# A change to a kernel

A Trainium2 kernel in raw Bass. Each change is traced through the code before it is run; then its result is given, and at the end why.

## The inputs

From the reference program:

~~~python
kernel_name = 'mk_prb_d1_jaxref_r4_3f738c'
~~~

The reference program's inputs, by name, type and shape:

~~~text
L0_attn_hidden_states: float32 [2, 1024, 1024]
L0_attn_q_weight: float32 [1024, 1024]
L0_attn_q_scale: float32 [1024]
L0_attn_k_weight: float32 [256, 1024]
L0_attn_k_scale: float32 [256]
L0_attn_v_weight: float32 [256, 1024]
L0_attn_v_scale: float32 [256]
L0_attn_o_weight: float32 [1024, 1024]
L0_attn_o_scale: float32 [1024]
L0_ffn_gate_w: int32 [1024, 3584]
L0_ffn_gate_z: int32 [8, 3584]
L0_ffn_gate_s: float32 [8, 3584]
L0_ffn_up_w: int32 [1024, 3584]
L0_ffn_up_z: int32 [8, 3584]
L0_ffn_up_s: float32 [8, 3584]
L0_ffn_down_w: int32 [3584, 1024]
L0_ffn_down_z: int32 [28, 1024]
L0_ffn_down_s: float32 [28, 1024]
~~~

## The kernel

This version passes the check below. Parts that the changes do not touch are left out, as marked.

~~~python
import concourse.bass as bass
from concourse import mybir
from contextlib import ExitStack
P = 128
T, H = 2048, 1024
S = 1024
KT = H // P
I = 3584
IT = I // P
PAIRS = IT // 2
D = 32
FQ, FK = 8, 2
NC = T // 512
# ... lines 14 to 73 left out
    def inc(self, ins):
        self.n += 1
        return ins.then_inc(self.sem, 1)
# ... lines 77 to 82 left out
def layer_kernel(nc, x, wq, sq, wk, sk, wv, sv, wo, so, gw, gz, gs, uw, uz, us, dw, dz, ds, out, zscr, wscr, yscr, kscr, vscr, rscr, xscr):
# ... lines 84 to 87 left out
    add, sub, mult, amin, amax, iseq = ALU.add, ALU.subtract, ALU.mult, ALU.min, ALU.max, ALU.is_equal
    ctx = ExitStack()
    with ctx:
# ... lines 91 to 113 left out
        clamped = view(zone_b, 62, 512)
        rv2 = view(zone_b, 64, 1024).rearrange("p (n c) -> p n c", n=2)
        def output(p):
            return rv2[:, p, :] if p < 2 else outs[:, p % 3, :]
# ... lines 118 to 129 left out
        ones = zone_d[:, 80:112]
        dcp = zone_d[:, 112:144].rearrange("p (n c) -> p n c", n=2)
        woT = view(zone_b, 20, 4096, f16).rearrange("p (k c) -> p k c", k=FQ)
        woraw = [view(zone_b, kb, 1024) for kb in (0, 8, 44, 48, 52, 12, 44, 8)]
        wosg = view(zone_b, 16, 1024, f16).rearrange("p (n c) -> p n c", n=2)
        yo2 = view(zone_b, 0, 1024).rearrange("p (n c) -> p n c", n=2)
        fino = view(zone_b, 4, 1024, i32).rearrange("p (n c) -> p n c", n=2)
        ro = view(zone_b, 36, 2048).rearrange("p (n c) -> p n c", n=4)
        snat = view(zone_b, 4, 1024)
        snat_g = snat[0:IT, :].rearrange("t (g c) -> t g c", g=KT)
        snat_u = snat[32:32 + IT, :].rearrange("t (g c) -> t g c", g=KT)
        snat_d = snat[64:64 + IT, :]
        hT = view(zone, 0, 28672, f16).rearrange("p (t h c) -> p t h c", t=IT, h=2)
        ring = view(zone, 112, 4096, f16).rearrange("p (n c) -> p n c", n=RING)
        sil = view(zone, 128, 2048).rearrange("p (n c) -> p n c", n=2)
        def x_half(hf):
            return xT[:, hf].rearrange("p h k t -> p (h k t)").bitcast(f32)
        znat = x_half(1)[0:IT, 0:3072].bitcast(i32)
        zf16 = x_half(1)[0:IT, 3072:4608].bitcast(f16)
        def sums(hf, oh):
            return x_half(hf)[:, 4096 * oh:4096 * oh + 4096].rearrange("p (o c) -> p o c", o=4)
        pairs = x_half(1).rearrange("p (j h c) -> p j h c", j=4, h=2)
        saved = xT[:, 1].rearrange("p h k t -> p (h k t)").rearrange("p (j c) -> p j c", j=4)
        def rows(hf, n):
            if hf == 0:
                return view(zone, 96 + 8 * (n % 2), 2048).rearrange("p (b c) -> p b c", b=4)
            return x_half(0)[:, 2048 * n:2048 * n + 2048].rearrange("p (b c) -> p b c", b=4)
        def turned(n):
            return view(zone, 88 + 4 * (n % 2), 1024).rearrange("p (b c) -> p b c", b=2)
        id32 = sb("id32", [P, P])
        id16 = sb("id16", [P, P], f16)
        zone_c = sb("zone_c", [P, 768])
        bn = zone_c[:, 0:NX * 12].rearrange("p (n c) -> p n c", n=NX)
        mask = zone_c[:, 256:768]
        mrow = zone_c[0:16, 0:256].bitcast(f16).rearrange("p (n h c) -> p n h c", n=2, h=2)
        tab = zone_c[:, 0:IT * 16].rearrange("p (t m g) -> p t m g", t=IT, m=2)
        dtab = zone_c[:, IT * 16:IT * 24].rearrange("p (t o) -> p t o", t=IT)
        cmx = zone_c[:, IT * 24:IT * 26].rearrange("p (t m) -> p t m", t=IT)
        sm = sb("sm", [P, 274])
        def cols(a, n):
            return sm[:, a:a + n]
        ssum, spar, cc = cols(0, 20), cols(20, 20), cols(40, 20)
        mv = cols(60, 32).rearrange("p (n c) -> p n c", n=NX)
        ve, sd_, rs, t4 = cols(92, 4), cols(96, 4), cols(100, 4), cols(104, 4)
        fl, mark = cols(108, NX), cols(124, NX)
        cm, cmr, fac, gam = cols(140, 3), cols(143, 3), cols(146, 3), cols(149, 1)
        pmx, pmr, pmr2 = (cols(190 + 28 * j, 28) for j in range(3))
        inv = view(zone_b, 12, 448).rearrange("p (t m g) -> p t m g", t=IT, m=2)
        dinv = view(zone_b, 12, 224).rearrange("p (t o) -> p t o", t=IT)
        few = zone_b[:, 12 * 256 + 448:12 * 256 + 896].bitcast(i32)
        flo = zone_b[:, 12 * 256 + 896:12 * 256 + 960]
        own = zone_b[:, 12 * 256 + 960:12 * 256 + 1024]
        diag = zone_b[0:2 * IT, 16 * 256:16 * 256 + 2 * IT]
        cmt = sm[0:2 * IT, 60:61]
        ps = ctx.enter_context(nc.psum_tensor("ps", [P, 8, 512], f32))
        def bank16(b):
            return ps[:, b, :].bitcast(f16)
        def turn_bank(i):
            return 2 if i in (1, 3) else 6
        def output_bank(n):
            return n % 4 if n < 12 else n % 6 if n < 36 else 3 + n % 3 if n < 46 else 6 + n % 2
        def output_before(n):
            same = [m for m in range(n) if output_bank(m) == output_bank(n)]
            return same[-1] if same else None
        def attention_bank(n):
            return n % 2 if n < 16 else 6 + n % 2
        names = """x_first0 x_first1 x_first2 x_first3 x_in1 x_in2 x_in3 w_in0 w_in1 w_in2 w_in3 w_in4 w_in5 w_in6 w_in7 par_in snat_in znat_in z_out ident sgn_done abs_done wT_pe wT_out wTv_out
            stat_ok std_ok norm_ok xc_ok h_ok l_ok xh_pe xl_pe xh_out xl_out xlv_out xh_in0 xh_in1 xl_in0 xl_in1 snat_pe z_ok cmx_ok cmt_pe dg_ok pmr_pe pmr_ok
# ... lines 198 to 204 stand in the diff
            y_out0 y_out1 y_out2 y_out3 wr_in0 wr_in1 wr_in2 wr_in3
            first_pe second_pe act_ok dve_ok hi_ok lo_ok add_ok half_ok mix_ok y_in0 y_in1 y_in2 y_in3 xr_in0 xr_in1 turn_pe turn_ok out_ok""".split()
        s = {n: sem(n) for n in names}
        WSRC = [(wq, i * P) for i in range(FQ)] + [(wk, i * P) for i in range(FK)] + [(wv, i * P) for i in range(FK)]
        NW = len(WSRC)
        QKV = [10, 11] + list(range(10))
        def channels(c, p):
            return QKV[p] if c < NC - 1 else ([10, 11, 8, 9] + list(range(8)))[p]
        def wait_sum(engine, u, j, hp):
            if by_vector(u, hp):
                engine.wait_ge(s["sumv_ok"], j + 1)
            elif u == UNITS - 1:
                engine.wait_ge(s["sum_ok"], duo_of(u, 0, 0) + j + 1)
            else:
                engine.wait_ge(s["sum_ok"], duo_of(u, j, hp) + 1)
        def by_dve(k):
            return k % 2 == 1 and k >= 7
        def wait_weights(engine, k):
            if by_dve(k):
                engine.wait_ge(s["wTv_out"], (k - 5) // 2)
            else:
                engine.wait_ge(s["wT_out"], k + 1 if k < 7 else k // 2 + 4)
        def wait_low_parts(engine, n):
            engine.wait_ge(s["xlv_out"], min(n, 2) if n < 4 else 3)
            if n >= 3:
                engine.wait_ge(s["xl_out"], 1 if n < 5 else n - 3)
        block = ctx.enter_context(nc.Block())
        @block.sync
        def _(sp):
            def load_x(c):
                for i in range(4 * c, 4 * c + 4):
                    load_tile(i)
            def load_tile(i):
                c, b, r0 = i // 4, i // 8, (i % 8) * P
                sp.dma_start(x_tile(i), quarters(x[b, r0:r0 + P, :])).then_inc(s[f"x_in{c}" if c else f"x_first{i}"], 16)
            def turn_tile(i):
                to = slice((i % 8) * P, (i % 8 + 1) * P)
                sp.wait_ge(s["h_ok"], i + 1)
                sp.dma_start_transpose(xT[:, i // 8, 0, :, to], hst[:, i % 2, :]).then_inc(s[f"xh_in{i % 2}"], 16)
                sp.wait_ge(s["l_ok"], i + 1)
                sp.dma_start_transpose(xT[:, i // 8, 1, :, to], lst[:, i % 2, :]).then_inc(s[f"xl_in{i % 2}"], 16)
            def load_w(k):
                if k >= 8:
                    sp.wait_ge(s["sgn_done"], k - 7)
                    sp.wait_ge(s["abs_done"], k - 7)
                src, w0 = WSRC[QKV[k]]
                sp.dma_start(wraw[:, k % 8, :], src[w0:w0 + P, :]).then_inc(s[f"w_in{k % 8}"], 16)
            load_x(0)
            for k in range(8):
                load_w(k)
            load_x(1)
            for k, (v, n, c0) in enumerate(((sq, FQ, 0), (sk, FK, 8), (sv, FK, 10), (so, FQ, 12))):
                sp.dma_start(spar[:, c0:c0 + n], v.rearrange("(t p) -> p t", p=P),
                             allow_slow_non_contiguous=True).then_inc(s["par_in"], 16)
            for k in range(8, NW):
                load_w(k)
            for m, zsrc in enumerate((gz, uz)):
                sp.dma_start(znat[:, m * 1024:(m + 1) * 1024].rearrange("t (g c) -> t g c", g=KT),
                             zsrc.rearrange("g (t c) -> t g c", c=P)).then_inc(s["znat_in"], 16)
            sp.dma_start(znat[:, 2048:3072], dz).then_inc(s["znat_in"], 16)
            for k, tiles in ((8, (10, 11, 14, 15)), (10, (8, 12))):
                sp.wait_ge(s["sgn_done"], k)
                sp.wait_ge(s["abs_done"], k)
                for i in tiles:
                    load_tile(i)
            turn_tile(4)
            sp.wait_ge(s["sgn_done"], NW)
            sp.wait_ge(s["abs_done"], NW)
# ... lines 273 to 293 left out
            def load_m(u):
                sp.wait_ge(s["mrow_ok"], u + 1)
# ... lines 296 to 303 left out
            def compact_sums(u):
                sp.wait_ge(s["evd_ok"], u + 1)
# ... lines 306 to 333 left out
            for j in range(4):
                sp.dma_start(xscr[j], saved[:, j, :]).then_inc(s["x_out"], 16)
# ... lines 336 to 340 left out
            def load_tables():
                sp.wait_ge(s["st_pe"], 32 * (UNITS - 2))
# ... lines 343 to 356 left out
            for e in range(STEPS):
                u, k = e // 16, e % 16
                if k == 0 and u + 3 < UNITS:
                    if u:
                        sp.wait_ge(s["st_pe"], 32 * u)
# ... lines 362 to 364 left out
                if u % 2 == 0 and k == 2 and u + 2 < UNITS:
                    if u:
                        sp.wait_ge(s["pv_pe"], round_of(u, 0))
# ... lines 368 to 378 left out
                if u == UNITS - 2 and k == 15:
                    sp.wait_ge(s["st_pe"], 32 * u + 32)
                    load_wo(0)
                    load_wo(1)
                if k == 14 and u + 3 < UNITS and u % 2 == 1:
                    sp.wait_ge(s["st_pe"], 32 * u + 32)
# ... lines 385 to 427 left out
            sp.wait_ge(s["pv_pe"], round_of(UNITS - 1, 5) + 1)
            wait_sum(sp, UNITS - 1, 2, 1)
            load_wo(2)
            sp.wait_ge(s["pv_pe"], round_of(UNITS - 1, 6) + 1)
# ... lines 432 to 438 left out
            for n in range(OUTPUTS):
# ... lines 440 to 451 left out
                elif n == 5:
                    sp.wait_ge(s["dn_pe"], ONES_ROUNDS)
                    load_wo(7)
                elif n == 12:
                    sp.wait_ge(s["wosgn_ok"], 5)
                    sp.wait_ge(s["woabs_ok"], 5)
                    load_block(0)
                    load_block(1)
                elif n == 18:
                    sp.wait_ge(s["ol_ok"], UNITS)
                    load_block(2)
                    load_block(3)
                elif n == 24:
                    for j in range(4):
                        sp.dma_start(saved[:, j, :], xscr[j]).then_inc(s["x_back"], 16)
                store_y(n)
            for j in range(4):
                sp.wait_ge(s[f"y_out{j}"], 16 * (OUTPUTS // 4))
            for k in range(RING, gu_block(0, IT - 1) + 1):
                load_block(k)
            for k in range(dn_block(0, 0, 0), dn_block(0, 0, 0) + RING):
                load_block(k)
            for oh in range(2):
                load_sums(0, oh)
            for k in range(dn_block(0, 0, 0) + RING, gu_block(1, 0) + RING):
                load_block(k)
            def turn_rows(j, n):
                sp.wait_ge(s["second_pe"], dn_visit(0, 1, IT - 1, 1) + 1)
                load_rows(0, n)
                load_rows(0, n + 1)
                load_block(gu_block(1, 2 * j + 2))
                load_block(gu_block(1, 2 * j + 3))
                store_rows(0, n)
                store_rows(0, n + 1)
                sp.wait_ge(s["out_ok"], 16 * (n + 2))
            turn_rows(TURNS[0], 0)
            turn_rows(TURNS[1], 2)
            for k in range(gu_block(1, 8), dn_block(1, 0, 0) + RING):
                load_block(k)
            for oh in range(2):
                load_sums(1, oh)
            for n in range(4):
                load_rows(1, n)
            for k in range(dn_block(1, 0, 0) + RING, 2 * HALF_BLOCKS):
                load_block(k)
            store_turned(0)
            store_turned(1)
            store_pair(2, 0)
            store_mixed(0)
            store_pair(2, 1)
            store_mixed(1)
            store_pair(3, 0)
            store_pair(3, 1)
            sp.wait_ge(s["out_ok"], 16 * (4 + 8))
        @block.gpsimd
        def _(pool):
            nc.gpsimd.memset(id32[:], 0.0).then_inc(s["ident"], 1)
            nc.gpsimd.memset(id16[:], 0.0).then_inc(s["ident"], 1)
            pool.wait_ge(s["ident"], 2)
            for m in (id32, id16):
                nc.gpsimd.affine_select(out=m[:], in_=m[:], compare_op=ALU.not_equal, fill=1.0, base=0,
                                        pattern=[[-1, P]], channel_multiplier=1).then_inc(s["ident"], 1)
            pool.wait_ge(s["cm_ok"], 1)
            nc.gpsimd.partition_all_reduce(cmr, cm, P, RMAX).then_inc(s["cmr_ok"], 1)
            def add_weights(n):
                t, m = n // 3, n % 3
                pool.wait_ge(s[f"preset{n % 4}"], 16 * (n // 4 + 1))
                if n >= 4:
                    pool.wait_ge(s[f"weights{n % 4}"], 16 * (n // 4))
                if m < 2:
                    src = (gw, uw)[m].rearrange("(g p) i -> p g i", p=P)[:, :, t * P:(t + 1) * P]
                    dst = wscr[t, m, :, :].rearrange("p (g c) -> p g c", g=KT)
# ... lines 524 to 533 stand in the diff
                if u == 0:
                    pool.wait_ge(s["x_out"], 64)
                    pool.wait_ge(s["qkv_pe"], 12 * NC)
                elif j == 0:
                    pool.wait_ge(s["quad_ok"], 16 * u)
                else:
                    pool.wait_ge(s["dn_pe"], ones_round(u - 1, j) + 1)
                nc.gpsimd.tensor_tensor(pairs[:, j, hp, :], prob[:, prob_slot(e), :], prob[:, prob_slot(e + 2), :], add).then_inc(s["sum_ok"], 1)
            def join_pairs(u):
                pool.wait_ge(s["sum_ok"], duo_of(u, 1, 1) + 1)
                nc.gpsimd.dma_start(pairs[:, 1, :, :], pairs[:, 0, :, :], accum_op=add, max_dma_last_dim=4096).then_inc(s["quad_ok"], 16)
            def divide(u):
                pool.wait_ge(s[f"rb_in{u % 2}"], 64 * (u // 2 + 1))
                nc.gpsimd.tensor_tensor(num[u % 3], num[u % 3], den[:, u % 2, :], mult).then_inc(s["mu_ok"], 1)
            def tail_of(u):
                pool.wait_ge(s["oh_ok"], u + 1)
                c0 = 512 * (u % 2)
                nc.gpsimd.tensor_tensor(qz[:, u // 2, 1, c0:c0 + 512], num[u % 3], qz[:, u // 2, 0, c0:c0 + 512], sub
                                        ).then_inc(s["ol_ok"], 1)
            for u in range(UNITS):
                for j in range(4):
                    for hp in range(2):
                        if not by_vector(u, hp):
                            add_pair(u, j, hp)
                    if j == 1 and joined(u):
                        join_pairs(u)
                    if u >= 2 and j == 1:
                        divide(u - 2)
                    if u >= 2 and j == 3:
                        tail_of(u - 2)
            for u in range(UNITS - 2, UNITS):
                divide(u)
                tail_of(u)
                for n in range(4) if u < UNITS - 1 else range(4, WEIGHTS_AHEAD):
                    add_weights(n)
            for j in range(4):
                pool.wait_ge(s[f"y_out{j}"], 16 * (OUTPUTS // 4))
            def split_hidden(hf, t):
                n = IT * hf + t
                pool.wait_ge(s["dve_ok"], gu_visit(hf, t, KT - 1) + 1)
                nc.gpsimd.tensor_copy(hT[:, t, 0, :], sil[:, t % 2, :]).then_inc(s["hi_ok"], 1)
                pool.wait_ge(s["hi_ok"], n + 1)
                nc.gpsimd.tensor_tensor(hT[:, t, 1, :], sil[:, t % 2, :], hT[:, t, 0, :], sub).then_inc(s["lo_ok"], 1)
            def add_attention(hf, oh, s2):
                pool.wait_ge(s["act_ok"], dn_visit(hf, oh, IT - 1, s2) + 1)
                pool.wait_ge(s[f"y_in{2 * hf + oh}"], 16)
                to = sums(hf, oh)[:, 2 * s2, :]
                nc.gpsimd.tensor_tensor(to, to, sil[:, s2, :], add).then_inc(s["add_ok"], 1)
            def mix_rows(hf, n):
                pool.wait_ge(s[f"xr_in{n % 2}"], 16 * (n // 2 + 1) if hf == 0 else 16 * 4)
                for b in (1, 3):
                    pool.wait_ge(s["half_ok"], 2 * (4 * hf + n) + (b + 1) // 2)
                    nc.gpsimd.tensor_tensor(rows(hf, n)[:, b, :], rows(hf, n)[:, b, :], turned(n)[:, b // 2, :], add).then_inc(s["mix_ok"], 1)
            for hf in range(HALVES):
                for t in range(IT):
                    if hf == 1 and t == 24:
                        pool.wait_ge(s["out_ok"], 16 * 4)
                    split_hidden(hf, t)
                    if hf == 0:
                        for n in range(WEIGHTS_AHEAD + 3 * t, min(WEIGHTS_AHEAD + 3 * t + 3, TILES)):
                            add_weights(n)
                    if hf == 1 and t % 2 == 1 and (t + 1) // 2 in TURNS:
                        n = 2 * TURNS.index((t + 1) // 2)
                        mix_rows(0, n)
                        mix_rows(0, n + 1)
                for oh in range(2):
                    for s2 in range(2):
                        add_attention(hf, oh, s2)
            mix_rows(1, 0)
            mix_rows(1, 1)
        @block.scalar
        def _(act):
# ... lines 606 to 659 left out
            def evac_output(c, p):
# ... lines 661 to 669 left out
                A(output(p), ps[:, output_bank(n), :], ACT.Copy, scale=cc[:, channels(c, p):channels(c, p) + 1]).then_inc(s["y_ok"], 1)
            def mask_output(c, p):
                n = 12 * c + p
                if n >= 1:
                    act.wait_ge(s["r_ok"], n)
                act.wait_ge(s["y_ok"], n + 1)
                A(mask, output(p), ACT.Abs, scale=0.0).then_inc(s["mask_ok"], 1)
            def head(c, p):
                f, b, s2 = channels(c, p), c // 2, c % 2
                act.wait_ge(s["r_ok"], 12 * c + p + 1)
# ... lines 680 to 683 left out
                A(z[:, f0, 0, s2 * 512:(s2 + 1) * 512], output(p), ACT.Copy, scale=fac[:, k:k + 1]).then_inc(s["h2_ok"], 1)
# ... lines 685 to 691 left out
            def exp_step(e):
                if e == 6:
                    act.wait_ge(s["kv_out"], 64)
                if e >= 8:
                    u, kt = (e - 8) // 16, (e - 8) % 16 // 2
                    act.wait_ge(s["pv_pe"], round_of(u, kt) + 1)
                    wait_sum(act, u, kt // 2, e % 2)
                for m in (2 * e, 2 * e + 1):
                    act.wait_ge(s["st_pe"], m + 1)
                    A(prob[:, prob_slot(e), m % 2 * 512:(m % 2 + 1) * 512], ps[:, 3 + m % 3, :], ACT.Exp,
                      scale=gam[:, 0:1]).then_inc(s["exp_ok"], 1)
            act.wait_ge(s["cm_ok"], 1)
            for c in range(NC):
                i = 4 * (c + 1)
                for p in range(12):
                    if (c, p) == (NC - 1, 11):
# ... lines 708 to 726 left out
                    if c + 1 < NC:
                        if p == 1:
                            deviation(c + 1)
                            if c + 2 == NC:
# ... lines 731 to 739 left out
                if c + 1 < NC:
                    head(c, 11)
            def evacuate_values(u):
                act.wait_ge(s["pv_pe"], round_of(u, 7) + 1)
                if u >= 3:
                    act.wait_ge(s["ol_ok"], u - 2)
                A(num[u % 3], ps[:, 6, :], ACT.Copy).then_inc(s["ev_ok"], 1)
            def evacuate_sums(u):
                act.wait_ge(s["dn_pe"], ONES_ROUNDS if u == UNITS - 1 else ones_before(u + 1))
                if u >= 2:
                    act.wait_ge(s["mu_ok"], u - 1)
                A(den[:, u % 2, :], ps[:, 7, :], ACT.Copy).then_inc(s["evd_ok"], 1)
# ... lines 752 to 768 left out
            evac_output(NC - 1, 11)
            for e in range(STEPS):
# ... lines 771 to 773 left out
                if e == 0:
                    mask_output(NC - 1, 11)
                elif e in (4, 7):
                    head(NC - 1, 10 + (e - 4) // 3)
# ... lines 778 to 798 left out
            act.wait_ge(s["tab_ok"], 1)
# ... lines 800 to 849 left out
        def _(dve):
            V = nc.vector
            ch = Tally(s["chain"])
            def settle():
                dve.wait_ge(s["chain"], ch.value())
# ... lines 855 to 863 left out
            def statistics(c):
                settle()
                for i in range(4 * c, 4 * c + 4):
                    ch.inc(V.bn_aggr(mv[:, i, :], bn[:, i, :]))
                settle()
# ... lines 869 to 872 left out
                settle()
                ch.inc(V.tensor_scalar(fl[:, b4], fl[:, b4], XS, None, mult))
            def inverse_deviation(c):
# ... lines 876 to 879 left out
                settle()
                ch.inc(V.tensor_tensor(t4, rs, rs, mult))
                settle()
                ch.inc(V.tensor_tensor(t4, t4, ve, mult))
                settle()
                ch.inc(V.tensor_scalar(t4, t4, -0.5, 1.5, mult, add))
                settle()
                ch.inc(V.tensor_tensor(rs, rs, t4, mult))
                settle()
            def normalise(tiles):
                for i in tiles:
                    j = i % 4
                    V.tensor_scalar(x_tile(i), x_tile(i), mv[:, i, 0:1], rs[:, j:j + 1], sub, mult
                                    ).then_inc(s["norm_ok"], 1)
                for i in tiles:
                    dve.wait_ge(s["norm_ok"], i + 1)
                    V.tensor_scalar(x_tile(i), x_tile(i), 64.0, -64.0, amin, amax).then_inc(s["xc_ok"], 1)
            def low(i):
                dve.wait_ge(s["h_ok"], i + 1)
                if i >= 6:
                    dve.wait_ge(s[f"xl_in{i % 2}"], 16 * ((i - 4) // 2))
                elif i >= 2:
                    dve.wait_ge(s["xl_pe"], i - 1)
                V.scalar_tensor_tensor(quarters(lst[:, i % 2, :]), x_tile(i), fl[:, i:i + 1], quarters(hst[:, i % 2, :]),
                                       mult, sub).then_inc(s["l_ok"], 1)
            for i in range(4):
                dve.wait_ge(s[f"x_first{i}"], 16)
                moments((i,))
            statistics(0)
            inverse_deviation(0)
            normalise((0, 1))
            normalise((2, 3))
            def place_low(i):
                dve.wait_ge(s["xl_pe"], i + 1)
                V.tensor_copy(xT[:, 0, 1, :, i * P:(i + 1) * P], bank16(turn_bank(i) + 1).rearrange("p (k c) -> p k c", k=KT)
                              ).then_inc(s["xlv_out"], 1)
            for i in range(3):
                low(i)
            place_low(0)
            low(3)
            place_low(1)
            place_low(3)
            for k in range(NW):
                magnitude(k)
            def place_weights(k):
                f = QKV[k]
                dve.wait_ge(s["wT_pe"], k + 1)
                V.tensor_copy(wT[:, :, f * P:(f + 1) * P], bank16(4 + k % 2).rearrange("p (k c) -> p k c", k=KT)
                              ).then_inc(s["wTv_out"], 1)
            dve.wait_ge(s["par_in"], 64)
            dve.wait_ge(s["abs_done"], NW)
            def channel_scales(a, b):
                ch.inc(V.tensor_scalar(cc[:, a:b], ssum[:, a:b], 1.0 / H, 1e-8, mult, amax))
                settle()
                ch.inc(V.tensor_tensor(cc[:, a:b], cc[:, a:b], spar[:, a:b], mult))
                settle()
                ch.inc(V.tensor_scalar(cc[:, a:b], cc[:, a:b], FMAX, -FMAX, amin, amax))
                settle()
            channel_scales(0, 12)
            ch.inc(V.tensor_scalar(cc[:, 0:12], cc[:, 0:12], 1.0 / XS, None, mult))
            settle()
            for j, (a, b) in enumerate(((0, 8), (8, 10), (10, 12))):
                ins = V.tensor_reduce(cm[:, j:j + 1], cc[:, a:b], AX, amax, apply_absolute_value=True)
                if j < 2:
                    ch.inc(ins)
                else:
                    ins.then_inc(s["cm_ok"], 1)
            dve.wait_ge(s["cmr_ok"], 1)
            ch.inc(V.tensor_scalar(cmr, cmr, 1e-30, None, amax))
            settle()
            ch.inc(V.reciprocal(fac, cmr))
            ch.inc(V.tensor_tensor(gam, cmr[:, 0:1], cmr[:, 1:2], mult))
            settle()
            ch.inc(V.tensor_scalar(gam, gam, (256.0 * 1024.0 / QB) ** 2 / float(D) ** 0.5, None, mult))
            V.tensor_scalar(fac, fac, QB / (256.0 * 1024.0), None, mult).then_inc(s["fac_ok"], 1)
            def negate_zeros():
                dve.wait_ge(s["znat_in"], 48)
                V.tensor_scalar(zf16, znat, -1.0, None, mult).then_inc(s["z_ok"], 1)
            def guard(y, r, f):
                ch.inc(V.tensor_scalar(r, y, 1e6, -1e6, amin, amax))
                ch.inc(V.tensor_scalar(f, y, 0.0, 0.0, mult, iseq))
# ... lines 961 to 979 stand in the diff
                dve.wait_ge(s["h2_ok"], 10 * c + p - 1)
                if (c, f) == (2, 9):
                    dve.wait_ge(s["xl_in0"], 96)
                    dve.wait_ge(s["xl_in1"], 96)
                z, f0, k = (qz, b * 8 + f, 0) if f < 8 else (kz, b * 2 + (f - 8), 1)
                V.scalar_tensor_tensor(z[:, f0, 1, s2 * 512:(s2 + 1) * 512], output(p), fac[:, k:k + 1],
                                       z[:, f0, 0, s2 * 512:(s2 + 1) * 512], mult, sub).then_inc(s["lq_ok"], 1)
            def row_max(i):
                u = i // 16
                if i % 16 == 0 and u >= 2:
                    dve.wait_ge(s["top_ok"], u - 1)
                for half in range(2):
                    dve.wait_ge(s["s_pe"], 2 * i + half + 1)
                    V.tensor_reduce(mxs[:, u % 2, half, i % 16:i % 16 + 1], ps[:, (2 * i + half) % 3, :], AX, amax).then_inc(s["max_ok"], 1)
            def top_max(u):
                dve.wait_ge(s["max_ok"], 32 * u + 32)
                V.tensor_reduce(mtop, mxs[:, u % 2, :, :].rearrange("p h c -> p c h"), AX, amax).then_inc(s["top_ok"], 1)
            def split_rows(u):
                dve.wait_ge(s["m_pe"], u + 1)
                m = ps[0:16, 7, 0:P]
                ch.inc(V.tensor_scalar(mrow[:, u % 2, 0, :], m, -1.0 / MU, None, mult))
                settle()
                V.scalar_tensor_tensor(mrow[:, u % 2, 1, :], m, -1.0 / MU, mrow[:, u % 2, 0, :], mult, sub).then_inc(s["mrow_ok"], 1)
            def invert(u):
                dve.wait_ge(s[f"dc_in{u % 2}"], 64 * (u // 2 + 1))
                V.reciprocal(dcp[:, u % 2, :], dcp[:, u % 2, :]).then_inc(s["rc_ok"], 1)
            place_weights(7)
            for c in range(NC):
                i = 4 * (c + 1)
                for p in range(12):
                    if c + 1 < NC:
                        if p == 0:
                            dve.wait_ge(s[f"x_in{c + 1}"], 64)
                            moments((i, i + 1))
                        elif p == 1:
                            if c == 0:
                                guard_output(0, 1)
                            moments((i + 2, i + 3))
                            statistics(c + 1)
                        elif p == 2:
                            inverse_deviation(c + 1)
                            normalise((i, i + 1))
                        elif p == 3:
                            normalise((i + 2, i + 3))
                        elif c == 0 and p == 4:
                            low(i)
                        elif c == 0 and 6 <= p < 9:
                            low(i + p - 5)
                        elif c and 5 <= p < 9:
                            low(i + p - 5)
                    for r in early_row(c, p, 0) + early_row(c, p, 1):
                        row_max(r)
                        if r == 15:
                            top_max(0)
                    if (c, p) == (3, 9):
                        split_rows(0)
                    if (c, p) == (NC - 1, 11):
                        break
                    if (c, p) != (0, 1):
                        guard_output(c, p)
                    if (c, p) in ((0, 5), (0, 9)):
                        place_weights(9 if p == 5 else 11)
                    if (c, p) == (0, 8):
                        negate_zeros()
                    if p >= 3:
                        tail(c, p - 1)
                if c + 1 < NC:
                    tail(c, 11)
            def add_pair(u, j, hp):
                e = 16 * u + 4 * j + hp
                dve.wait_ge(s["exp_ok"], 2 * (e + 3))
                if j == 0:
                    dve.wait_ge(s["quad_ok"], 16 * u)
                else:
                    dve.wait_ge(s["dn_pe"], ones_round(u - 1, j) + 1)
                V.tensor_tensor(pairs[:, j, hp, :], prob[:, prob_slot(e), :], prob[:, prob_slot(e + 2), :], add).then_inc(s["sumv_ok"], 1)
            def limited(table, sizes, wide, mask):
                ch.inc(V.scalar_tensor_tensor(sizes, table, -1.0, table, mult, amax))
                settle()
                ch.inc(V.tensor_tensor(mask, sizes, wide, ALU.is_lt))
                settle()
                dve.nop(nofuse=True)
                ch.inc(V.copy_predicated(table, mask, wide))
                settle()
            def table_sizes():
# ... lines 1065 to 1069 left out
                settle()
                V.tensor_reduce(cmx, tab, AX, amax, apply_absolute_value=True).then_inc(s["cmx_ok"], 1)
                dve.wait_ge(s["cmx_ok"], 1)
            def common_maxima():
                dve.wait_ge(s["cmt_pe"], 1)
                ch.inc(V.tensor_reduce(cmt, ps[0:2 * IT, 0, 0:P], AX, amax))
                settle()
                V.tensor_scalar(diag, ps[0:2 * IT, 0, P:P + 2 * IT], cmt, None, mult).then_inc(s["dg_ok"], 1)
            def common_product():
# ... lines 1079 to 1081 left out
                settle()
# ... lines 1083 to 1085 left out
            floor, kept, few2 = flo[:, 0:56], own[:, 0:56], few.rearrange("p (a g) -> p a g", g=KT)
            dmx, dfl, dkept = cmx.rearrange("p t m -> p (t m)")[:, 0:FQ], flo[:, 56:64], own[:, 56:64]
            def quotients(part):
                if part == 0:
                    dve.wait_ge(s["wosgn_ok"], 6)
                    dve.wait_ge(s["woabs_ok"], 6)
                    most = cmx.rearrange("p t m -> p (t m)")
                    ch.inc(V.tensor_scalar(floor, most, FLOOR, 1e-36, mult, amax))
                    ch.inc(V.tensor_scalar(kept, most, 0.0, None, ALU.not_equal))
                    settle()
                    limited(flat, inv.rearrange("p t m g -> p (t m) g"), floor.unsqueeze(2).broadcast_to([P, 56, KT]), few2)
                elif part == 1:
                    ch.inc(V.reciprocal(inv, tab))
                    settle()
                elif part == 2:
                    ch.inc(V.tensor_tensor(tab[:, :, :, 0:KT - 1], tab[:, :, :, 0:KT - 1], inv[:, :, :, 1:KT], mult))
                    ch.inc(V.tensor_tensor(tab[:, :, :, KT - 1], tab[:, :, :, KT - 1], kept.rearrange("p (t m) -> p t m", m=2), mult))
                    ch.inc(V.tensor_scalar(pmr, pmr, XS * XS, 1e-30, mult, amax))
                    settle()
                elif part == 3:
                    ch.inc(V.reciprocal(pmx, pmr))
                    settle()
                    ch.inc(V.scalar_tensor_tensor(tab[:, :, 1, KT - 1], pmx, 2.0 ** -12, tab[:, :, 1, KT - 1], mult, mult))
                    ch.inc(V.tensor_scalar(pmr, pmr, 2.0 ** 12, None, mult))
                    settle()
                    ch.inc(V.tensor_tensor(dtab, dtab, pmr.unsqueeze(2).broadcast_to([P, IT, FQ]), mult))
                    settle()
                elif part == 4:
                    by_tile = dtab.rearrange("p t o -> p o t")
                    ch.inc(V.tensor_reduce(dmx, by_tile, AX, amax, apply_absolute_value=True))
                    settle()
                    ch.inc(V.tensor_scalar(dfl, dmx, FLOOR, 1e-36, mult, amax))
                    ch.inc(V.tensor_scalar(dkept, dmx, 0.0, None, ALU.not_equal))
                    settle()
                elif part == 5:
                    limited(dtab, dinv, dfl.unsqueeze(1).broadcast_to([P, IT, FQ]), few[:, 0:224].rearrange("p (t o) -> p t o", t=IT))
                elif part == 6:
                    ch.inc(V.reciprocal(dinv, dtab))
                    settle()
                elif part == 7:
                    ch.inc(V.tensor_tensor(dtab[:, 0:IT - 1, :], dtab[:, 0:IT - 1, :], dinv[:, 1:IT, :], mult))
                    ch.inc(V.tensor_tensor(dtab[:, IT - 1, :], dtab[:, IT - 1, :], dkept, mult))
                    settle()
                    dve.sem_inc(s["tab_ok"], 1)
            def output_magnitude(i):
                dve.wait_ge(s[f"wo_in{i % 4}"], 16 * (i // 4 + 1))
                V.tensor_reduce(ssum[:, 12 + i:13 + i], woraw[i], AX, add,
                                apply_absolute_value=True).then_inc(s["woabs_ok"], 1)
            def output_scales(group):
                a, b = WO_GROUPS[group]
                dve.wait_ge(s["woabs_ok"], b)
                channel_scales(12 + a, 12 + b)
                V.tensor_scalar(cc[:, 12 + a:12 + b], cc[:, 12 + a:12 + b], fac[:, 2:3], None, mult).then_inc(s["co_ok"], 1)
            def evac_output_weights(i):
                dve.wait_ge(s["woT_pe"], i + 1)
                V.tensor_copy(woT[:, i, :], bank16(2 + i % 2)).then_inc(s["woT_out"], 1)
            def evacuate_values(u):
                dve.wait_ge(s["pv_pe"], round_of(u, 7) + 1)
                dve.wait_ge(s["ol_ok"], u - 2)
                V.tensor_copy(num[u % 3], ps[:, 6, :]).then_inc(s["ev_ok"], 1)
            def evacuate_sums(u):
                dve.wait_ge(s["dn_pe"], ones_before(u + 1))
                dve.wait_ge(s["mu_ok"], u - 1)
                V.tensor_copy(den[:, u % 2, :], ps[:, 7, :]).then_inc(s["evd_ok"], 1)
            for i in range(EARLY, LEAD):
                row_max(i)
            for e in range(STEPS):
                u, k = e // 16, e % 16
                if e == 1:
# ... lines 1155 to 1163 stand in the diff
                if k == 7 and u + 1 < UNITS:
                    split_rows(u + 1)
                if u == UNITS - 2 and k == 9:
                    table_sizes()
                if u == UNITS - 2 and k == 10:
                    common_maxima()
                if k == 14 and u:
                    invert(u - 1)
                if u == UNITS - 2 and k == 11:
                    common_product()
                    ch.inc(V.tensor_scalar(fac[:, 2:3], cmr[:, 2:3], 256.0 * 1024.0 / QB, None, mult))
                    settle()
                if u == UNITS - 1:
                    if k == 1:
                        evacuate_values(u - 1)
                    elif k == 5:
                        evacuate_sums(u - 1)
                    if k == 2:
                        output_magnitude(0)
                    elif k == 8:
                        output_magnitude(1)
                        output_scales(0)
                    elif k == 9:
                        evac_output_weights(0)
                    if by_vector(u, 1) and k % 4 == 3:
                        add_pair(u, k // 4, 1)
            def guard_attention(n):
                dve.wait_ge(s["yo_ok"], n + 1)
                if n >= 4:
                    dve.wait_ge(s[f"y_out{n % 4}"], 16 * (n // 4))
                if n >= 2:
                    dve.wait_ge(s["acc_ok"], n - 1)
                guard(yo2[:, n % 2, :], ro[:, n % 4, :], fino[:, n % 2, :]).then_inc(s["acc_ok"], 1)
            evacuate_values(UNITS - 1)
            for j in (2, 3):
                for hp in range(2):
                    wait_sum(dve, UNITS - 1, j, hp)
            for n in range(OUTPUTS):
                guard_attention(n)
                if n % 2 == 0 and n // 2 + 1 < FQ:
                    evac_output_weights(n // 2 + 1)
                if n == 0:
                    output_magnitude(2)
                elif n == 1:
                    output_magnitude(3)
                elif n == 2:
                    output_magnitude(4)
                    output_scales(1)
                    invert(UNITS - 1)
                elif n in (3, 5, 7):
                    output_magnitude(5 + (n - 3) // 2)
                    if n == 7:
                        output_scales(2)
                elif 13 <= n < 28 and n % 2 == 1:
                    quotients((n - 13) // 2)
            def dve_up(hf, t, g):
                v, s2 = gu_visit(hf, t, g), t % 2
                pair = ps[:, 4 * s2 + 2:4 * s2 + 4, :]
                dve.wait_ge(s["second_pe"], v + 1)
                if g < KT - 1:
                    V.tensor_scalar(pair, pair, tab[:, t, 1, g:g + 1], None, mult).then_inc(s["dve_ok"], 1)
                else:
                    dve.wait_ge(s["act_ok"], v + 1)
                    h = sil[:, s2, :].rearrange("p (a c) -> p a c", a=2)
                    V.scalar_tensor_tensor(h, pair, tab[:, t, 1, g:g + 1], h, mult, mult).then_inc(s["dve_ok"], 1)
            def dve_down(hf, oh, it, s2):
                o = 4 * oh + 2 * s2 + 1
                pair = ps[:, 4 * s2 + 2:4 * s2 + 4, :]
# ... lines 1232 to 1261 left out
        def _(pe):
# ... lines 1263 to 1286 left out
            def row_scores(i, half):
# ... lines 1288 to 1293 left out
                if c >= 3:
                    pe.wait_ge(s["max_ok"], c - 2)
                else:
                    pe.wait_ge(s["y_ok"], max(n for n in range(36) if output_bank(n) == c) + 1)
# ... lines 1298 to 1302 left out
                last.then_inc(s["s_pe"], 1)
            def maxima_rows(u):
                pe.wait_ge(s["top_ok"], u + 1)
                if u >= 2:
                    pe.wait_ge(s["evd_ok"], u - 1)
                MM(ps[0:16, 7, 0:P], mtop, id32[:], start=True, stop=True).then_inc(s["m_pe"], 1)
            def project(c, p):
# ... lines 1310 to 1319 left out
                if n == 46:
                    pe.wait_ge(s["v_out"], 2 * NC)
                elif n == 47:
                    pe.wait_ge(s["mrow_ok"], 1)
                if output_before(n) is not None:
                    pe.wait_ge(s["y_ok"], output_before(n) + 1)
# ... lines 1326 to 1335 left out
            def turn_values(c):
                for fv in range(2):
                    pe.wait_ge(s["r_ok"], 12 * c + fv + 1)
# ... lines 1339 to 1347 left out
            def key_scores(m):
# ... lines 1349 to 1352 left out
                if m >= 3:
                    pe.wait_ge(s["exp_ok"], m - 2)
# ... lines 1355 to 1357 left out
                last.then_inc(s["st_pe"], 1)
            def values(u, kt):
                pe.wait_ge(s["exp_ok"], 2 * (16 * u + 2 * kt + 2))
                if kt == 0:
                    if u % 2 == 0:
                        pe.wait_ge(s[f"v_in{u // 2 % 2}"], 16 * (u // 4 + 1))
                    if u:
                        pe.wait_ge(s["ev_ok"], u)
                    else:
                        pe.wait_ge(s["y_ok"], 12 * NC - 1)
# ... lines 1368 to 1370 left out
                last.then_inc(s["pv_pe"], 1)
            def pair_sums(u, j):
# ... lines 1373 to 1375 left out
                if j == 1 and joined(u):
                    pe.wait_ge(s["quad_ok"], 16 * (u + 1))
                if j == first:
                    pe.wait_ge(s["mrow_ok"], min(u + 2, UNITS))
                    if u:
                        pe.wait_ge(s["evd_ok"], u)
                    else:
                        pe.wait_ge(s["y_ok"], 12 * NC)
# ... lines 1384 to 1386 left out
                last.then_inc(s["dn_pe"], 1)
            def turn_tables():
                pe.wait_ge(s["snat_in"], 48)
                pe.wait_ge(s["max_ok"], 2 * STEPS)
# ... lines 1391 to 1422 left out
            for c in range(NC):
                i = 4 * (c + 1)
                for p in range(12):
# ... lines 1426 to 1434 left out
                    if (c, p) == (3, 7):
                        pe.wait_ge(s["v_out"], 2 * NC)
# ... lines 1437 to 1440 left out
            pe.wait_ge(s["y_ok"], 12 * NC - 2)
            pe.wait_ge(s["const_ok"], 2)
# ... lines 1443 to 1493 left out
            for n in range(OUTPUTS):
                if n == 16:
                    pe.wait_ge(s["ol_ok"], UNITS)
                    pe.wait_ge(s["ev_ok"], UNITS)
                    pe.wait_ge(s["evd_ok"], UNITS)
# ... lines 1499 to 1503 left out
            def pe_gate_up(hf, t, g):
                v, s2, buf = gu_visit(hf, t, g), t % 2, gu_block(hf, t) % RING
                if (hf, t, g) == (1, 0, 0):
                    pe.wait_ge(s["x_back"], 64)
# ... lines 1508 to 1593 left out
~~~

## The check

Each version is built for the chip and then run in the instruction-level simulator with its race detector on. The run must end, and the outputs must be finite and agree with the reference within bounds. A version can fail by a data race, a semaphore race, a deadlock, NaN or inf, wrong values, a read of memory that it has not written, or a refusal by the build. The simulator fills memory that was never written with NaN and refuses most reads of bytes that still belong to an earlier tile.

## Change 1, to the kernel above

~~~diff
--- before.py
+++ after.py
@@ -198,7 +198,7 @@
             cm_ok cmr_ok fac_ok chain
             qkv_pe y_ok mask_ok r_ok h2_ok lq_ok v_pe v_out
             kv_out q_in0 q_in1 q_in2 q_in3 m_in0 m_in1 m_in2 m_in3 k_in0 k_in1 v_in0 v_in1 const_ok
-            s_pe max_ok top_ok m_pe mrow_ok sumv_ok tab_ok st_pe exp_ok pv_pe dn_pe sum_ok ev_ok evd_ok quad_ok x_out x_back
+            s_pe max_ok top_ok m_pe mrow_ok sumv_ok tab_ok st_pe exp_ok pv_pe dn_pe sum_ok ev_ok evd_ok quad_ok x_out x_back clamp_ok
             dc_in0 dc_in1 rc_ok rs_out rb_in0 rb_in1 mu_ok oh_ok ol_ok
             preset0 preset1 preset2 preset3 weights0 weights1 weights2 weights3 wgu_in0 wgu_in1 wd_in evb_ok
             wo_in0 wo_in1 wo_in2 wo_in3 wosgn_ok woabs_ok woT_pe woT_out co_ok o_pe yo_ok ro_ok acc_ok
@@ -524,10 +524,19 @@
                 else:
                     src, dst = dw[t * P:(t + 1) * P, :], wscr[t, m, :, :]
                 nc.gpsimd.dma_start(dst, src, accum_op=add, max_dma_last_dim=4096).then_inc(s[f"weights{n % 4}"], 16)
+            def clamp_output(n):
+                pool.wait_ge(s["y_ok"], n + 1)
+                if n:
+                    pool.wait_ge(s["r_ok"], n)
+                nc.gpsimd.tensor_scalar(clamped, output(n % 12), 1e6, -1e6, amin, amax).then_inc(s["clamp_ok"], 1)
+            for n in range(36):
+                clamp_output(n)
             pool.wait_ge(s["kv_out"], 32)
             nc.gpsimd.memset(kst[96:98, :, :], MU).then_inc(s["const_ok"], 1)
             pool.wait_ge(s["const_ok"], 1)
             nc.gpsimd.memset(ones, 1.0).then_inc(s["const_ok"], 1)
+            for n in range(36, 48):
+                clamp_output(n)
             def add_pair(u, j, hp):
                 n, e = duo_of(u, j, hp), 16 * u + 4 * j + hp
                 pool.wait_ge(s["exp_ok"], 2 * (e + 3))
@@ -961,19 +970,12 @@
                 settle()
                 dve.nop(nofuse=True)
                 return V.copy_predicated(r, f, y)
-            def clamp_output(c, p):
-                n = 12 * c + p
-                dve.wait_ge(s["y_ok"], n + 1)
-                if n:
-                    dve.wait_ge(s["r_ok"], n)
-                ch.inc(V.tensor_scalar(clamped, output(p), 1e6, -1e6, amin, amax))
             def keep_numbers(c, p):
-                settle()
+                dve.wait_ge(s["clamp_ok"], 12 * c + p + 1)
                 dve.wait_ge(s["mask_ok"], 12 * c + p + 1)
                 dve.nop(nofuse=True)
                 V.copy_predicated(output(p), mask.bitcast(i32), clamped).then_inc(s["r_ok"], 1)
             def guard_output(c, p):
-                clamp_output(c, p)
                 keep_numbers(c, p)
             def tail(c, p):
                 f, b, s2 = channels(c, p), c // 2, c % 2
@@ -1155,9 +1157,7 @@
                     keep_numbers(NC - 1, 11)
                 if e + LEAD < STEPS:
                     row_max(e + LEAD)
-                if e == 0:
-                    clamp_output(NC - 1, 11)
-                elif e in (4, 7):
+                if e in (4, 7):
                     tail(NC - 1, 10 + (e - 4) // 3)
                 if k == 6 and u + 1 < UNITS:
                     top_max(u + 1)
~~~

### Trace

1. The diff, hunk by hunk.
- Hunk 1 adds the semaphore `clamp_ok`.
- Hunk 2 adds `clamp_output(n)` to the GpSimd stream. It waits on `y_ok` and `r_ok`, reads `output(n % 12)`, writes `clamped` and increments `clamp_ok`. n = 0..35 stand before the `kv_out` wait and the two `const_ok` memsets, n = 36..47 after them and before the `add_pair` loop.
- Hunk 3 removes the VectorE clamp. In `keep_numbers`, `settle()` becomes `dve.wait_ge(s["clamp_ok"], 12 * c + p + 1)`.
- Hunk 4 removes `clamp_output(NC - 1, 11)` at e == 0.

2. Operand legality. `clamped = view(zone_b, 62, 512)`, and `output(p)` is `rv2[:, p, :]` or `outs[:, p % 3, :]`. `rv2` is a view of `zone_b`. The definition of `outs` is left out. `keep_numbers` already writes `output(p)` with an SBUF mask, and `evac_output` copies into it out of `ps`, so it is the evacuation target and not `ps`. The Trainium skill, PSUM — Partial Sum Buffer, bars GpSimd from PSUM only. The op is `tensor_scalar` with two immediates and min/max on fp32. The index is right: `n % 12` equals p for n = 12c + p.

3. Counts. `clamp_ok` gets 36 + 12 = 48 increments from one engine in order. `keep_numbers(c, p)` waits for 12c + p + 1: 1 at (0,0), 18 at (1,5), 48 at (3,11), which runs at e == 1. Can a wait be met by a different increment? Clamp n issues only after `r_ok` ≥ n, and keep n−1 gives that value only after `clamp_ok` ≥ n. The increments therefore form a strict chain and each value has one producer.

4. The single buffer `clamped`.
- Write n against read n−1: `pool.wait_ge(s["r_ok"], n)`, where `r_ok` is incremented by the `copy_predicated` that reads it.
- Read n after write n: the `clamp_ok` wait.
- Write n against write n−1 on GpSimd: the Trainium skill, GPSIMD Engine Reference, warns that consecutive Pool instructions are not a barrier. The chain `clamp_ok` ≥ n, keep n−1, `r_ok` ≥ n orders them by completion.
- First write n = 0 waits on `y_ok` ≥ 1, the wait the VectorE version had. That version also came after all VectorE work before the c loop. GpSimd here comes after `cm_ok`, which VectorE raises after every `magnitude(k)`. Only `place_weights(7)` and `moments((4, 5))` fall outside that order, and they name `wT`, PSUM and the x tiles. Whether an earlier view covers kilobytes 62 to 64 of `zone_b` is in the lines left out. The other printed views cut from `zone_b` itself end by 56 KiB (`woraw` at 52) or start at 64.

5. `output(p)` accesses. GpSimd reads after `y_ok` ≥ n + 1. `copy_predicated` overwrites it after `clamp_ok` ≥ n + 1, so the read has finished. The next ScalarE write of the same slot waits in left-out lines of `evac_output`. Every consumer of that slot (`head`, `turn_values`) waits on `r_ok` ≥ n + 1, which follows the clamp. The removed VectorE wait on `y_ok` is still implied twice, through `clamp_ok` and through `mask_ok` (`act.wait_ge(s["y_ok"], n + 1)`).

6. The removed `settle()` and the removed `dve.wait_ge(s["r_ok"], n)`. Which `ch.inc` instructions relied on them?
- `statistics(c)` ends in an unsettled `ch.inc` on `fl`, read later by `low(i)`. At p == 2 `inverse_deviation` runs several `settle()` calls, the last at its end, and `low` comes at p ≥ 4. For c = 0 in the prologue the same call follows directly.
- `ch.inc` on `gam` precedes `fac_ok`. ScalarE reads it in `exp_step`, long after the settle that opens `statistics(1)` at (0,1).
- `moments` is settled by the first line of `statistics`.
- `fac[:, k:k + 1]` in `tail` carries `fac_ok`, and `tail` waits on `h2_ok`, from `head`, which reads the same `fac` and waits on `r_ok`. That also orders `tail`'s read of `output(p)` after keep.
- `split_rows`, `table_sizes` and the rest settle themselves.
- Keep n after keep n−1 is still ordered through `clamp_ok`.
Each dependency has its own closing wait.

7. Can GpSimd block on `kv_out` ≥ 32 before clamp 36? Clamp 35 needs `r_ok` ≥ 35 and `y_ok` ≥ 36, given by chunks 0 to 2. Then GpSimd waits on `kv_out` ≥ 32, two DMA completions. The stores are left out, so the producer is not printed. The other printed wait is `act.wait_ge(s["kv_out"], 64)` at e == 6. That follows `head(NC - 1, 10)` at e == 4 and precedes `head(3, 11)` at e == 7. In chunk 3, `channels` gives [10, 11, 8, 9, 0..7], so the keys of batch 1 finish at p = 2, 3. `kz` is indexed `b * 2 + (f - 8)` with b = c // 2, so batch 0's two key tiles are complete after chunk 1, whose tails for p = 10, 11 need only `r_ok` ≥ 24. The values 32 and 64 fit two stores per batch, the first pair needing nothing from chunk 3. The printed sync stream has no wait on `r_ok`, though its lines 273 to 342 are partly left out. No printed line closes a cycle here.

8. Clamps 36 to 47 before `add_pair`. Clamp 47 needs `y_ok` ≥ 48, from `evac_output(NC - 1, 11)` ahead of the ScalarE e loop. That needs projection 47, with `pe.wait_ge(s["mrow_ok"], 1)`, raised by `split_rows(0)` at (3,9) before `guard_output(3, 9)`. It also needs `r_ok` ≥ 47 from `guard_output(3, 10)`. None of these waits on `sum_ok`. `pe.wait_ge(s["const_ok"], 2)` is raised before clamp 36, and it now follows clamp 35, which TensorE passes earlier through `r_ok`. In the other direction, `exp_step` first calls `wait_sum` at e = 8. GpSimd reaches `add_pair(0, 0, 0)` right after clamp 47, without waiting for keep 47. Keep 47 at e == 1 waits on `mask_ok` 48 from e == 0. The order is acyclic.

9. The memsets now run later, after `r_ok` ≥ 35. Their readers wait on `const_ok`, and they gain ordering. The last write of `clamped` is followed by keep 47, as in the old order, so any later reuse of those bytes through `r_ok` or VectorE order is covered.

10. Values. Min and max against ±1e6 select an operand and round nothing, so finite outputs match the VectorE clamp. Sharing of the SBUF port pair between VectorE and GpSimd blocks per instruction and costs time only.

11. Weighing. No printed line gives a certain fault. The riskiest new access is the GpSimd write of `clamped` against the previous `copy_predicated`, closed by `pool.wait_ge(s["r_ok"], n)`. The remaining risk is a hang if the unprinted `kv_out` stores depend on chunk 3, and after that an unordered first write of `clamped`. The forecast is a pass.

Verdict before the run: it passes the check (chance of passing: 80 in 100).

### Result

The version failed with a data race.

~~~text
RaceCondition: Serialization hazard (Pool instruction with Q7 core 6 writing SBUF partitions 96-111 then Pool instruction with Q7 core 0 writing SBUF partitions 96-111): the earlier instruction is Pool instruction #48 and engine Pool is only synchronized with Pool instructions through #47 when the current instruction issues; two Q7 cores both reading, or both writing, the same 16 SBUF partitions at the same time can corrupt data and hang the Pool engine (seen on trn2 hardware). Make the Pool engine wait for the earlier instruction's completion before it issues the current one.
Earlier instruction:
I-1867 :  PL TensorScalarPtr wait:S[r_ok]>=35 out=[dt.float32@zone_set+32256:[[35584, 128], [1, 512]]] in=[dt.float32@zone_set+31744:[[35584, 128], [1, 512]], 1000000, -1000000] op0=AluOpType.min reverse0=False op1=AluOpType.max reverse1=False apply_transpose=False is_tensor_scalar_addr=False is_scalar_tensor_tensor=False is_tensor_tensor_scan=False negate_second_output=False  update:S[clamp_ok]++1
Current instruction:
I-1869 :  PL Memset wait:S[kv_out]>=32 out=[dt.float16@zone_set+6873088:[[71168, 2], [1, 2048]]] mode=Const constant=29696  update:S[const_ok]++1
~~~

## Trying a fix

The message sets Pool instruction #48, clamp 35 (`wait:S[r_ok]>=35`, `clamp_ok`++1), against the memset of `kst[96:98, :, :]`. Pool is known finished only through #47. Cores are counted from an operand's start partition: `clamped` starts at 0, so core 6 writes partitions 96-111; the memset starts at 96, so core 0 writes there. `r_ok` ≥ 35 proves clamp 34 finished, and `kv_out` ≥ 32 does not prove clamp 35 has. The change's loop `for n in range(36):` before this memset set it off. A repair has to supply clamp 35's completion on Pool: `clamp_ok` ≥ 36. Waiting on `r_ok` ≥ 36 would also do, but adds a VectorE step. The `ones` memset already waits on `const_ok`; it and clamps 36 to 47 start at partition 0, so their cores match.

~~~diff
--- before.py
+++ after.py
@@ -533,4 +533,5 @@
                 clamp_output(n)
             pool.wait_ge(s["kv_out"], 32)
+            pool.wait_ge(s["clamp_ok"], 36)
             nc.gpsimd.memset(kst[96:98, :, :], MU).then_inc(s["const_ok"], 1)
             pool.wait_ge(s["const_ok"], 1)
~~~

Clamps 0 to 35 give exactly 36 increments, all issued earlier on Pool, so the wait ends and the memset follows clamp 35's completion. Clamp 36 raises the count only after this wait, so no semaphore race or cycle arises. Space and values stay as they are. The remaining risk is a second fault in clamps 36 to 47 or in the VectorE waits that the change removed, some of whose partners are likely in left-out lines. A pass is the likelier outcome. Chance of passing: 80 in 100.

The patched version passed the check.

The run confirms that one completion wait ends the reported hazard, and that the forecast's possible second fault does not appear in the check; the patched version was not run on a chip. The patch cures the fault and keeps the whole change. It gives up only the overlap of clamp 35 with the issue of the `kst[96:98, :, :]` memset. The `ones` memset and clamp 36 passed with no wait added between them.

## Why change 1 failed

The deciding rule comes from the message: two different Q7 cores must not both write, or both read, the same 16 partitions at once. The two outputs in the message are disjoint byte ranges of `zone_set`, so the rule does not need an overlap of bytes. In the original kernel `partition_all_reduce` preceded the memset, and VectorE awaits its completion through `cmr_ok` before its loop over `c`. That the unprinted `kv_out` stores follow it is likely. The message reports corruption and hangs on trn2.

The trace in hindsight. Step 9 went wrong: "Their readers wait on `const_ok`, and they gain ordering." It checked the memsets' readers only and did not ask whether clamp 35 has finished when the first memset issues.

Step 4 cited the warning on consecutive Pool instructions but applied it only to clamp against clamp. The printed code gave two signs. The new neighbour covers two partitions starting at 96 while the clamp covers all 128, and the passing kernel already puts `pool.wait_ge(s["const_ok"], 1)` between that memset and the `ones` memset, which writes another view.

In step 8, "it now follows clamp 35" speaks of `const_ok` reaching 2 and does not show that clamp 35 has finished when the first memset issues. Step 8 also passed clamp 47 into `add_pair` without a neighbour check, but the patched version adds no wait there and passes, so that pair was no fault. In step 4, "Only `place_weights(7)` and `moments((4, 5))`" leaves out the VectorE work on `cmr`, `fac` and `gam` after `cm_ok`; it names columns of `sm`, so nothing followed from the omission. In step 5, "Every consumer of that slot" leaves out `mask_output`, which reads `output(p)` behind `y_ok` ≥ n + 1 and not behind `r_ok` ≥ n + 1; `keep_numbers` awaits that read through `mask_ok`, so this too was no fault.

Step 11's "No printed line gives a certain fault" fell with step 9. The hang ranked first there did not appear in the patched version, which keeps the `kv_out` wait between clamps 35 and 36.

To carry over. When instructions are inserted into the GpSimd stream, compare the start partitions of their operands with those of the Pool instructions that may still be running. Where different starts, such as 96 and 0, let two different cores both write, or both read, the same 16 partitions, the later instruction needs a wait on the earlier one's completion, even when they touch different bytes. Operands that start at the same partition give each partition to the same core and do not meet this hazard.
